# A change to a kernel

A Trainium2 kernel in raw Bass for eight cores. Each change is traced through the code before it is run; then its result is given, and at the end why.

## The inputs

From the reference program:

~~~python
kernel_name = 'mk_vit_tower_d2_tok_img768_r4_a6e4ff'
~~~

The reference program's inputs, by name, type and shape, before any split over the cores:

~~~text
x: float32 [32, 3, 96, 96]
L0_tok_W: float32 [192, 3, 16, 16]
L0_tok_b: float32 [192]
L0_attn_w_qkv: float32 [192, 576]
L0_attn_tab_vk: float32 [30, 16]
L0_attn_tab_hk: float32 [30, 16]
L0_attn_tab_vv: float32 [30, 16]
L0_attn_tab_hv: float32 [30, 16]
L0_attn_w_proj: float32 [192, 192]
L0_attn_b_proj: float32 [192]
L0_ffn_P: float32 [8, 192, 16]
L0_ffn_C: float32 [8, 64, 16]
L0_ffn_W1: float32 [8, 64, 16, 32]
L0_ffn_b1: float32 [8, 64, 32]
L0_ffn_W2: float32 [8, 64, 32, 16]
L0_ffn_b2: float32 [8, 64, 16]
L0_ffn_G1: float32 [128, 64]
L0_ffn_g1b: float32 [64]
L0_ffn_G2: float32 [64, 192]
L0_ffn_g2b: float32 [192]
L1_attn_norm_scale: float32 [192]
L1_attn_norm_bias: float32 [192]
L1_attn_W_attn: float32 [192, 576]
L1_attn_b_attn: float32 [576]
L1_attn_W_proj: float32 [192, 192]
L1_attn_b_proj: float32 [192]
L1_attn_sinks: float32 [12]
L1_attn_rezero: float32 [1]
L1_ffn_w_in: float32 [1024, 192]
L1_ffn_g_in: float32 [192]
L1_ffn_w_out: float32 [192, 512]
L1_ffn_g_out: float32 [512]
~~~

## The kernel

This version passes the check below. Parts that the changes do not touch are left out, as marked.

~~~python
import concourse.bass as bass
from concourse import mybir
from contextlib import ExitStack
F32, BF16 = mybir.dt.float32, mybir.dt.bfloat16
ACT, ALU, AX = mybir.ActivationFunctionType, mybir.AluOpType, mybir.AxisListType
CORES = 8
ALL_IMAGES, SIDE, PATCH = 32, 96, 16
IMAGES = ALL_IMAGES // CORES
GRID = SIDE // PATCH
TOK = GRID * GRID
NT = IMAGES * TOK
PER = 2
GROUPS = IMAGES // PER
GT = PER * TOK
E = 192
EC = E // 2
HEADS, HD = 12, 16
HP = 32
HG = HEADS // 4
QW = 64
NTW = (IMAGES - 1) * TOK + QW
PK = 3 * PATCH * PATCH // 128
ROWS, COLS = 7, 5
S_, R_, M_, H_, TOPK, G_ = 8, 16, 64, 32, 4, 64
CH = M_ * H_ // 128
UNITS = S_ * CH
HU = UNITS // 2
HELD = 96
W1_COLS = M_ * H_ + S_ * M_ * H_ // (S_ * R_)
EBLK = M_ // 32
FF = 512
LN_EPS, RMS_EPS, Q_EPS = 1e-5, 1e-6, 1e-5
NEG, TAKEN, SENTINEL = -1e30, -1e38, -3e38
ROUND = 1.5 * 2.0 ** 23
W_PARTS, Z_PARTS = (0, 1, 0, 1, 0, 2), (0, 0, 1, 1, 2, 0)
PRODUCTS = len(W_PARTS)
BIAS_ROW = R_ * PRODUCTS
STACK = BIAS_ROW + 3
MAIN, QUAD = 128, 32
LEFT = NT - MAIN
HALVES = 2
HH = S_ // HALVES
VH = HH + 1
W1_CHUNKS = 4
W_CHUNKS, W_CHUNK, W_FROM, W_AT = 4, 512, 8, 11
def spread(ap, axis, n):
    ap = ap.unsqueeze(axis)
    shape = list(ap.shape)
    shape[axis] = n
    return ap.to_broadcast(shape)
def group(p):
    return slice(p * GT, (p + 1) * GT)
def images(ap):
    return ap.rearrange("p (b t) -> p b t", t=TOK)
def out_quadrant(j):
    return 2 * (j % 2) + j // 2
def position_classes(ap):
    v = images(ap)
    grid = v[:, :, 1:TOK].rearrange("p b (r c) -> p b r c", c=COLS)
    return ([grid[:, :, r, :] for r in range(ROWS)] + [grid[:, :, :, c] for c in range(COLS)] + [v[:, :, 0:1]])
CLASSES = ROWS + COLS + 1
KEY_SLOTS = ROWS + 1
class LayerNorm:
    def __init__(self, nc, tag, sem, sb, ps, banks, ident, eps, src, xnT, scale=None, bias=None):
        self.eps = eps
        self.nc, self.ps, self.banks, self.ident, self.src, self.xnT = nc, ps, banks, ident, src, xnT
        self.scale, self.bias = scale, bias
        self.stats, self.mean_var = sb(f"{tag}_stats", [GT, GROUPS, 6]), sb(f"{tag}_mean_var", [GT, GROUPS, 2])
        self.rstd, self.xn = sb(f"{tag}_rstd", [GT, GROUPS]), sb(f"{tag}_xn", [GT, GROUPS, E])
        self.steps, self.rooted, self.inverted, self.normed = (sem(f"{tag}_{n}") for n in
                                                               ("steps", "rooted", "inverted", "normed"))
        self.turned, self.copied = sem(f"{tag}_turned"), sem(f"{tag}_copied")
    def token_stats(self, dve, ready, p):
        dve.wait_ge(ready, p + 1)
        self.nc.vector.bn_stats(self.stats[:, p, :], self.src[:, p, :]).then_inc(self.steps, 1)
    def token_mean_var(self, dve, p):
        dve.wait_ge(self.steps, 2 * p + 1)
        self.nc.vector.bn_aggr(self.mean_var[:, p, :], self.stats[:, p, :]).then_inc(self.steps, 1)
    def normalise(self, dve, p):
        dve.wait_ge(self.rooted, p + 1)
        self.nc.vector.reciprocal(self.rstd[:, p:p + 1], self.rstd[:, p:p + 1]).then_inc(self.inverted, 1)
        dve.wait_ge(self.inverted, p + 1)
        self.nc.vector.tensor_scalar(self.xn[:, p, :], self.src[:, p, :], self.mean_var[:, p, 0:1],
                                     self.rstd[:, p:p + 1], ALU.subtract, ALU.mult).then_inc(self.normed, 1)
    def vector(self, dve, ready, make):
        make(0)
        self.token_stats(dve, ready, 0)
        make(1)
        self.token_mean_var(dve, 0)
        dve.wait_ge(self.steps, 2)
        self.token_stats(dve, ready, 1)
        self.token_mean_var(dve, 1)
        for p in range(GROUPS):
            self.normalise(dve, p)
    def vector_one_by_one(self, dve, ready, make):
        for p in range(GROUPS):
            make(p)
            self.token_stats(dve, ready, p)
            self.token_mean_var(dve, p)
        for p in range(GROUPS):
            self.normalise(dve, p)
    def scalar_roots(self, act):
        for p in range(GROUPS):
            act.wait_ge(self.steps, 2 * p + 2)
            self.nc.scalar.activation(self.rstd[:, p:p + 1], self.mean_var[:, p, 1:2], ACT.Sqrt,
                                      bias=self.eps).then_inc(self.rooted, 1)
    def tensor(self, pe, p):
        pe.wait_ge(self.normed, p + 1)
        for a in range(2):
            last = self.nc.tensor.transpose(self.ps[0:EC, self.banks[p], a * GT:(a + 1) * GT],
                                            self.xn[:, p, a * EC:(a + 1) * EC], self.ident[0:GT, 0:GT])
        last.then_inc(self.turned, 1)
    def turned_rows(self, p):
        return self.ps[0:EC, self.banks[p], 0:2 * GT].rearrange("e (a t) -> e a t", a=2)
    def scalar(self, act, p):
        act.wait_ge(self.turned, p + 1)
        turned = self.turned_rows(p)
        if self.scale is None:
            self.nc.scalar.copy(self.xnT[0:EC, :, group(p)], turned).then_inc(self.copied, 1)
        else:
            for a in range(2):
                last = self.nc.scalar.activation(self.xnT[0:EC, a, group(p)], turned[:, a, :], ACT.Identity,
                                                 scale=self.scale[:, a:a + 1], bias=self.bias[:, a:a + 1])
            last.then_inc(self.copied, 1)
    def vector_out(self, dve, p):
        dve.wait_ge(self.turned, p + 1)
        for a in range(2):
            last = self.nc.vector.tensor_scalar(self.xnT[0:EC, a, group(p)], self.turned_rows(p)[:, a, :],
                                                self.scale[:, a:a + 1], self.bias[:, a:a + 1], ALU.mult, ALU.add)
        last.then_inc(self.copied, 1)
    def await_tokens(self, eng):
        eng.wait_ge(self.copied, GROUPS)
class Attention:
    GROUP_COLS = 128
    TURNED = ((4, 5), (7, 6))
    SUMS = ((0, 1), (2, 3))
    def __init__(self, nc, tag, sem, sb, ps, ident, QT, KT, va, UT, start, rows, sinks=None):
        self.nc, self.ps, self.ident, self.QT, self.KT, self.va, self.UT = nc, ps, ident, QT, KT, va, UT
        self.start, self.sinks = start, sinks
        self.keys = TOK if sinks is None else TOK + 1
        self.per = 1 if sinks is None else 2
        self.probs = [sb(f"{tag}_probs{p}", [128, HEADS * QW]) for p in range(GROUPS)]
        self.pt = [sb(f"{tag}_probs_by_key{p}", [128, HEADS // 2, 128]) for p in range(GROUPS)]
        self.top, self.den = sb(f"{tag}_row_max", [128, GROUPS, HEADS]), sb(f"{tag}_row_sum", [128, GROUPS, HEADS])
        self.inverse = sb(f"{tag}_sums_inverse", [128, GROUPS, HEADS])
        self.share, self.share_ready = sb(f"{tag}_share", [128, GROUPS, HG, 4, rows]), sem(f"{tag}_share")
        self.spread_done = sem(f"{tag}_shares_spread")
        self.cleared, self.scored, self.shifted = sem(f"{tag}_cleared"), sem(f"{tag}_scored"), sem(f"{tag}_shifted")
        self.steps, self.exp_ready = sem(f"{tag}_softmax_steps"), sem(f"{tag}_exp")
        self.turned, self.summed = sem(f"{tag}_turned"), sem(f"{tag}_summed")
        self.turned_copied = [sem(f"{tag}_turned_copied{p}") for p in range(GROUPS)]
        self.sums_copied = [sem(f"{tag}_sums_copied{p}") for p in range(GROUPS)] if sinks is None else None
        self.n = 0
    def gpsimd(self, pool):
        for p in range(GROUPS):
            self.nc.gpsimd.memset(self.probs[p][:, :].rearrange("q (h x) -> q h x", x=QW)[:, :, self.keys:QW],
                                  0.0).then_inc(self.cleared, 1)
        if self.sinks is not None:
            self.nc.gpsimd.memset(self.share[:, :, :, :, HD:], 0.0).then_inc(self.cleared, 1)
    def scores(self, pe, p):
        cols = p * self.GROUP_COLS
        if self.start is not None:
            for j in range(4):
                self.nc.tensor.matmul(self.ps[:, j, cols:cols + HG * TOK], self.start[0], self.start[1], start=True,
                                      stop=False, skip_group_check=True)
        for g in range(HG):
            for bb in range(PER):
                at = g * NT + (p * PER + bb) * TOK
                for j in range(4):
                    last = self.nc.tensor.matmul(
                        self.ps[QW * bb:QW * bb + TOK, j, cols + g * TOK:cols + (g + 1) * TOK],
                        self.QT[HP * j:HP * (j + 1), at:at + TOK], self.KT[HP * j:HP * (j + 1), at:at + TOK],
                        start=self.start is None, stop=True, skip_group_check=True)
        last.then_inc(self.scored, 1)
    def turn(self, pe, p):
        pe.wait_ge(self.cleared, GROUPS)
        pe.wait_ge(self.exp_ready, p + 1)
        for n in range(HEADS // 2):
            pair = self.probs[p][:, n * 128:(n + 1) * 128]
            out = self.ps[:, self.TURNED[p][n // 4], n % 4 * 128:(n % 4 + 1) * 128]
            last = self.nc.tensor.transpose(out, pair, self.ident[:, :])
            if n == 3:
                last.then_inc(self.turned, 1)
        last.then_inc(self.turned, 1)
    def weighted_sums(self, pe, p):
        pe.wait_ge(self.shifted, self.per * GROUPS)
        pe.wait_ge(self.turned_copied[p], 2)
        for g in range(HG):
            for bb in range(PER):
                for j in range(4):
                    row, jj, quad = QW * (j % 2), j // 2, HP * out_quadrant(j)
                    at = g * GT + bb * TOK
                    out = self.ps[quad:quad + HP, self.SUMS[p][j % 2], at:at + TOK]
                    last = self.nc.tensor.matmul(out, self.va[row:row + TOK, p * PER + bb, 2 * g + jj, :],
                                                 self.pt[p][row:row + TOK, 2 * g + jj, QW * bb:QW * bb + TOK],
                                                 start=True, stop=True)
        last.then_inc(self.summed, 1)
    def spread_shares(self, pe, p, out):
        pe.wait_ge(self.share_ready, p + 1)
        queries = self.ident[:, :].rearrange("q (b x) -> q b x", x=QW)[:, :, 0:TOK]
        for g in range(HG):
            last = self.nc.tensor.matmul(images(out(g)), self.share[:, p, g, :, :].rearrange("q j d -> q (j d)"), queries,
                                         start=True, stop=True)
        last.then_inc(self.spread_done, 1)
    def by_head(self, ap):
        return ap.rearrange("q (j g) -> q j g", j=4)
    def scores_of(self, p):
        cols = p * self.GROUP_COLS
        return self.ps[:, 0:4, cols:cols + HG * TOK].rearrange("q j (g k) -> q j g k", g=HG)
    def probs_of(self, p):
        return self.probs[p][:, :].rearrange("q (g j x) -> q j g x", j=4, g=HG)
    def shift(self, dve, p):
        nc, top = self.nc, self.top[:, p, :]
        dve.wait_ge(self.scored, GROUPS)
        nc.vector.reduce_max(self.by_head(top), self.scores_of(p), AX.X).then_inc(self.steps, 1)
        self.n += 1
        dve.wait_ge(self.steps, self.n)
        if self.sinks is not None:
            nc.vector.tensor_tensor(top, top, self.sinks[:, :], ALU.max).then_inc(self.steps, 1)
            self.n += 1
            dve.wait_ge(self.steps, self.n)
        nc.vector.tensor_tensor(self.probs_of(p)[:, :, :, 0:TOK], self.scores_of(p), spread(self.by_head(top), 3, TOK),
                                ALU.subtract).then_inc(self.shifted, 1)
        if self.sinks is not None:
            nc.vector.tensor_tensor(self.probs_of(p)[:, :, :, TOK], self.by_head(self.sinks), self.by_head(top),
                                    ALU.subtract).then_inc(self.shifted, 1)
    def scalar_exp(self, act, p):
        act.wait_ge(self.shifted, self.per * (p + 1))
        part = self.probs[p][:, :].rearrange("q (h x) -> q h x", x=QW)[:, :, 0:self.keys]
        self.nc.scalar.activation(part, part, ACT.Exp).then_inc(self.exp_ready, 1)
    def sum_up(self, dve, p):
        dve.wait_ge(self.exp_ready, p + 1)
        self.nc.vector.reduce_sum(self.by_head(self.den[:, p, :]), self.probs_of(p)[:, :, :, 0:self.keys], AX.X).then_inc(
            self.steps, 1)
        self.n += 1
        dve.wait_ge(self.steps, self.n)
        self.nc.vector.reciprocal(self.inverse[:, p, :].rearrange("q (g odd jj) -> q g jj odd", g=HG, odd=2),
                                  self.den[:, p, :].rearrange("q (jj odd g) -> q g jj odd", g=HG, odd=2)).then_inc(
            self.steps, 1)
        self.n += 1
        dve.wait_ge(self.steps, self.n)
        if self.sinks is not None:
            dve.wait_ge(self.cleared, GROUPS + 1)
        self.nc.vector.tensor_copy(self.share[:, p, :, :, 0:HD].rearrange("q g j d -> q (g j) d"),
                                   spread(self.inverse[:, p, :], 2, HD)).then_inc(self.share_ready, 1)
    def copy_turned(self, eng, copy, p, half):
        eng.wait_ge(self.turned, 2 * p + half + 1)
        first, last = 4 * half, (4, HEADS // 2)[half]
        copy(self.pt[p][:, first:last, :].rearrange("k n q -> k (n q)"),
             self.ps[:, self.TURNED[p][half], 0:(last - first) * 128]).then_inc(self.turned_copied[p], 1)
    def copy_sums(self, eng, copy, p, half):
        eng.wait_ge(self.summed, p + 1)
        rows = slice(64 * half, 64 * (half + 1))
        copy(self.UT[rows, :, group(p)], self.ps[rows, self.SUMS[p][half], 0:HG * GT].rearrange(
            "f (g q) -> f g q", g=HG)).then_inc(self.sums_copied[p], 1)
    def await_sums(self, eng, p):
        eng.wait_ge(self.sums_copied[p], 2)
def free_size(shape):
    n = 1
    for k in shape[1:]:
        n *= k
    return n
PACKS = {
# ... lines 264 to 276 left out
X_LOADS = [(0, 1), (1, 2), (2, 4), (4, PK)]
EARLY_PACKS = ("w1", "qkv0", "places0", "keys0", "sums0")
def program(nc, ins, shapes, ins_types, out):
    with ExitStack() as ctx:
        def sem(name):
            return ctx.enter_context(nc.semaphore(name))
        def allocator(stack):
            return lambda name, shape, dt=F32: stack.enter_context(nc.sbuf_tensor(name, shape, dt))
        sb, opening, closing = allocator(ctx), ExitStack(), ExitStack()
        early, late = allocator(opening), allocator(closing)
        ps = ctx.enter_context(nc.psum_tensor("banks", [128, 8, 512], F32))
        held, tiles, loaded = {}, {}, {}
# ... lines 289 to 307 left out
        def load(eng, pack):
            for tile, src in tiles[pack]:
                eng.dma_start(tile[:], src).then_inc(loaded[pack], 16)
        def await_pack(eng, pack):
            eng.wait_ge(loaded[pack], 16 * len(tiles[pack]))
# ... lines 313 to 315 left out
        ident = held["ident"]
# ... lines 317 to 321 left out
        w_sums, all_ones = sb("w_sums", [128, 2, W_CHUNKS]), sb("all_ones", [128, 128])
# ... lines 323 to 337 left out
        WT = S_ // 2
# ... lines 339 to 367 left out
        base_ready, k0_ready, v0_ready = sem("q0_scaled"), sem("k0_ready"), sem("v0_ready")
# ... lines 369 to 375 left out
        attn0 = Attention(nc, "a0", sem, early, ps, ident, QT0, KT0, va0, UT0, None, HD)
        opening.close()
        ctx.enter_context(closing)
        W = M_ + TOPK
# ... lines 380 to 383 left out
        w_rest = late("weight_rest", [128, HALVES, VH * M_])
        w_parts = late("weight_parts", [128, HALVES, VH * EBLK, 3, 32], BF16)
        xnT2 = late("xnT2_and_ones", [EC + 1, 2, NTW])
        QT1, KT1 = late("QT1", [128, HG * NT]), late("KT1", [128, HG * NT])
        k1_roped = late("k1_roped_parts", [128, HG * NT])
        va1 = late("va1", [128, IMAGES, HEADS // 2, HP])
        norm2 = LayerNorm(nc, "ln2", sem, late, ps, (3, 4), ident, held["eps"][0:GT, 0:1], h2, xnT2[:, :, 0:NT], held["norm_scale"],
                          held["norm_bias"])
        attn1 = Attention(nc, "a1", sem, late, ps, ident, QT1, KT1, va1, None,
                          (held["identb"][:, :], held["mask1"][:, :]), HP, held["sinks"])
        hiding = ExitStack()
        hidden = allocator(hiding)("hidden", [128, HELD * NT])
        q1_done, k1_done, v1_done = sem("q1_product"), sem("k1_product"), sem("v1_product")
        q1_ready, k1_parts, k1_folded, k1_ready, v1_ready = (sem("q1_ready"), sem("k1_parts"), sem("k1_folded"),
                                                             sem("k1_ready"), sem("v1_ready"))
        out1_done = sem("out1_product")
        hiding.close()
        OT1, share1 = late("OT1", [128, HG, NT]), late("share1", [128, GROUPS, HG * GT])
        share1_ready, o1_ready = sem("share1_ready"), sem("o1_ready")
# ... lines 403 to 422 left out
        def head_columns(bank, rows=128):
            return ps[0:rows, bank, 0:HG * NT]
        def q_of_group(ap, p):
            return ap.rearrange("f (g b t) -> f g b t", g=HG, t=TOK)[:, :, PER * p:PER * (p + 1), :]
        def unit(u):
            half, rest = divmod(u, HU)
            row, rest = divmod(rest, EBLK * HH)
            blk, j = divmod(rest, HH)
            return half, j, row + 8 * blk, row
        def triple(t):
            return range(3 * t, min(3 * t + 3, UNITS))
        TRIPLES = -(-UNITS // 3)
        def sextet(i):
            return range(6 * i, min(6 * i + 6, UNITS))
        SEXTETS = -(-UNITS // 6)
        def at_unit(u):
            return u % HELD * NT
        def triples_of(i):
            return (sextet(i)[-1]) // 3 + 1
        def turned_parts(bank):
            return ps[0:96, bank, :].bitcast(BF16)[:, 0:VH * MAIN].rearrange("m (j t) -> m j t", t=MAIN)
        def turned_weights(bank):
            return ps[:, bank, VH * MAIN // 2:VH * MAIN // 2 + NT]
        WEIGHT_CHUNKS = [(k, c) for k, n in enumerate((2 * 2 * FF, 4 * E)) for c in range(-(-n // W_CHUNK))]
        def weight_totals():
            return ps[:, pair_of_sextet(W_AT), 512 - 2 * W_CHUNKS:512]
        def stay_warm(n, bank):
            for _ in range(n):
                nc.tensor.matmul(ps[:, bank, :], zeros[:, 0:128], zeros[:, :], start=True, stop=True)
        HALF = HH * M_
        SBANK = (6, 7)
        PAIR = (3, 5)
        ROUTE1 = 4
        def pair_of_half(h):
            return PAIR[(0, 1 + ROUTE1)[h] % 2]
        def pair_of_sextet(i):
            return PAIR[(1 + i if i < ROUTE1 else 2 + i) % 2]
        def by_block(ap):
            return ap.rearrange("t (n m) -> t n m", m=32)
        def weights_flat(h):
            return by_block(ex[:, h, :, :].rearrange("t s m -> t (s m)"))
        def cut_weights(eng, ops, h):
            parts, left = w_parts[:, h, :, :, :], by_block(w_rest[:, h, :])
            eng.wait_ge(weighed, h + 1)
            ops.tensor_copy(parts[:, :, 0, :], weights_flat(h)).then_inc(w_cut[h], 1)
            eng.wait_ge(w_cut[h], 1)
            ops.tensor_tensor(left, weights_flat(h), parts[:, :, 0, :], ALU.subtract).then_inc(w_cut[h], 1)
            eng.wait_ge(w_cut[h], 2)
            ops.tensor_copy(parts[:, :, 1, :], left).then_inc(w_cut[h], 1)
            eng.wait_ge(w_cut[h], 3)
            ops.tensor_tensor(parts[:, :, 2, :], left, parts[:, :, 1, :], ALU.subtract).then_inc(w_cut[h], 1)
        def copy_parts(copy, h, blk):
            own = g_stack[:, HH * (EBLK * h + blk):HH * (EBLK * h + blk + 1), :]
            parts = turned_parts(pair_of_half(h) + blk)
            copy(own[:, :, 0:MAIN], parts[:, 0:HH, :]).then_inc(g_copied[h], 1)
            copy(own[:, :, MAIN:NT], parts[:, HH, :].rearrange("m (j t) -> m j t", t=QUAD)[:, :, 0:LEFT]).then_inc(
                g_copied[h], 1)
        def preload(function, column):
            nc.scalar.activation(act_junk[0:1, column:column + 1], zeros[0:1, 0:1], function)
        VBANK = 6
        def bank_bf16(rows, bank, width):
            return ps[0:rows, bank, :].bitcast(BF16)[:, 0:width]
        def load_x(eng, k):
            lo, hi = X_LOADS[k]
            eng.dma_start(emb[:, lo:hi, :], ins["emb"][:, lo:hi, :]).then_inc(emb_loaded[k], 16)
        with nc.Block() as block:
# ... lines 489 to 495 left out
                def part_stacked(n):
                    sp.wait_ge(w1_cut, (1, 3, 4)[n])
                    for k, part in enumerate(W_PARTS):
                        if part == n:
                            sp.dma_start(w_stack[k:BIAS_ROW:PRODUCTS, :, :],
                                         w1_parts[n][:, 0:M_ * H_]).then_inc(w1_stacked, 16)
                    sp.dma_start(w_stack[BIAS_ROW + n:BIAS_ROW + n + 1, :, :],
                                 w1_parts[n][:, M_ * H_:W1_COLS]).then_inc(w1_stacked, 16)
# ... lines 504 to 515 left out
            def _(pe):
# ... lines 517 to 532 left out
                stay_warm(4, 7)
                pe.wait_ge(norm0.steps, 4)
                stay_warm(4, 7)
                await_pack(pe, "first")
# ... lines 537 to 551 left out
                def values(xnT, step, w, done):
                    for b in range(IMAGES):
                        for odd in range(2):
                            for a in range(2):
                                last = nc.tensor.matmul(
                                    ps[QW * odd:QW * (odd + 1), VBANK, b * EC:(b + 1) * EC], xnT[:, a, b * step:b * step + QW],
                                    w[:, a, odd * EC:(odd + 1) * EC], start=a == 0, stop=a == 1)
                    last.then_inc(done, 1)
                def by_classes(matrices, src, bank, done):
                    out = head_columns(bank, matrices.shape[2])
                    for n, (cols, to) in enumerate(zip(position_classes(src), position_classes(out))):
                        last = nc.tensor.matmul(to, matrices[:, n, :], cols, start=n == 0, stop=n == CLASSES - 1,
                                                skip_group_check=True)
                    last.then_inc(done, 1)
# ... lines 566 to 575 left out
                            if i == len(sides[side]) - 1:
                                last.then_inc((q0_classed, q0_by_column)[side], 1)
                stay_warm(3, 2)
                pe.wait_ge(k0_ready, 1)
                pe.wait_ge(q0_ready, 1)
                attn0.scores(pe, 0)
                pe.wait_ge(q0_ready, 2)
                attn0.scores(pe, 1)
                values(xnT0, TOK, held["wv0"], v0_done)
                pe.wait_ge(attn0.shifted, 1)
                stay_warm(2, 7)
                attn0.turn(pe, 0)
                stay_warm(2, 7)
                pe.wait_ge(v0_ready, 1)
                attn0.turn(pe, 1)
                for p in range(GROUPS):
                    attn0.weighted_sums(pe, p)
                    stay_warm(2, (4, 7)[p])
                for p in range(GROUPS):
                    attn0.spread_shares(pe, p, lambda g: ps[0:4 * HD, 4, g * NT + p * GT:g * NT + (p + 1) * GT])
                await_pack(pe, "sums0")
                for p in range(GROUPS):
                    attn0.await_sums(pe, p)
                by_classes(held["value_classes"], UT0[:, :, :].rearrange("p g t -> p (g t)"), 0, o0_classed)
                def project_out(p, w, src, done):
                    for g in range(HG):
                        last = nc.tensor.matmul(ps[0:GT, 1 + p, 0:E], src[:, g, group(p)], w[:, g, :], start=g == 0,
                                                stop=g == HG - 1)
                    last.then_inc(done, 1)
# ... lines 605 to 644 left out
                            last = nc.tensor.transpose(to[:, j, :], parts, held["identb"][:, :])
# ... lines 646 to 663 left out
                def first(t):
                    if t == 2:
                        pe.wait_ge(z_copied, 2)
                    if t >= 3:
                        pe.wait_ge(gelu_done, t - 2)
                    for u in triple(t):
                        half, j, c, _ = unit(u)
                        s = HH * half + j
                        last = nc.tensor.matmul(ps[:, t % 3, (u % 3) * NT:(u % 3 + 1) * NT],
                                                w_stack[:, s, c * 128:(c + 1) * 128], z_stack[:, s, :], start=True,
                                                stop=True)
                    last.then_inc(h_done, 1)
                def spread_weights(i):
# ... lines 677 to 682 left out
                    if i >= 2 and i != ROUTE1 + 1:
                        pe.wait_ge(mult_done, i - 1 if i < ROUTE1 else i if i == ROUTE1 else i - 1)
                    if i == W_AT:
                        pe.wait_ge(w_measured, len(WEIGHT_CHUNKS))
# ... lines 687 to 750 left out
                for p in range(GROUPS):
                    nc.tensor.matmul(ps[0:GT, 1 + p, 0:E], gated[:, group(p)], held["G2"][:, :], start=True,
                                     stop=True).then_inc(g2_done, 1)
                stay_warm(11, 7)
                for p in range(GROUPS):
# ... lines 756 to 759 left out
                for bank, w, done in ((5, "wk1", k1_done), (6, "wq1", q1_done)):
                    for g in range(HG):
                        for a in range(2):
                            last = nc.tensor.matmul(ps[:, bank, g * NT:(g + 1) * NT], held[w][:, a, g, :],
                                                    xnT2[:, a, 0:NT], start=a == 0, stop=a == 1)
                    last.then_inc(done, 1)
                pe.wait_ge(k1_parts, 1)
                nc.tensor.matmul(head_columns(4), held["fold"][:, :], k1_roped[:, :], start=True, stop=True).then_inc(
                    k1_folded, 1)
                stay_warm(3, 7)
                pe.wait_ge(q1_ready, 1)
                pe.wait_ge(k1_ready, 1)
                attn1.scores(pe, 0)
                attn1.scores(pe, 1)
                values(xnT2, TOK, held["wv1"], v1_done)
                pe.wait_ge(attn1.shifted, 1)
                stay_warm(3, 7)
                attn1.turn(pe, 0)
                stay_warm(2, 7)
# ... lines 779 to 820 left out
            def _(act):
# ... lines 822 to 830 left out
                act.wait_ge(q0_done, 1)
                nc.scalar.mul(base[:, :], head_columns(4), HD ** -0.5).then_inc(base_ready, 1)
                act.wait_ge(q0_by_column, 1)
                for p in range(GROUPS):
                    nc.scalar.copy(q_of_group(QT0[:, :], p), q_of_group(head_columns(7), p)).then_inc(q0_halved, 1)
                def copy_values(va, done, ready):
                    act.wait_ge(done, 1)
                    nc.scalar.copy(va[:, :, :, 0:HD], ps[:, VBANK, 0:IMAGES * EC].rearrange(
                        "k (b h d) -> k b h d", b=IMAGES, d=HD)).then_inc(ready, 1)
                attn0.scalar_exp(act, 0)
                act.wait_ge(va0_started, 1)
                copy_values(va0, v0_done, v0_ready)
                attn0.scalar_exp(act, 1)
                attn0.copy_turned(act, nc.scalar.copy, 0, 1)
                attn0.copy_turned(act, nc.scalar.copy, 1, 1)
                attn0.copy_sums(act, nc.scalar.copy, 0, 0)
                attn0.copy_sums(act, nc.scalar.copy, 0, 1)
                attn0.copy_sums(act, nc.scalar.copy, 1, 0)
                act.wait_ge(attn0.spread_done, GROUPS)
                nc.scalar.copy(share0[:, :, :].rearrange("f g t -> f (g t)"), head_columns(4)[0:4 * HD, :]).then_inc(
                    share0_ready, 1)
                preload(ACT.Sqrt, 7)
# ... lines 853 to 860 left out
                def copy_z(half):
                    act.wait_ge(z_stacked, half + 1)
                    banks = slice(2 * half, 2 * half + 2)
                    nc.scalar.copy(z_stack[0:BIAS_ROW, :, :].rearrange("k (q s) t -> k q (s t)", s=2)[:, banks, :],
                                   ps[0:BIAS_ROW, banks, 0:2 * NT]).then_inc(z_copied, 1)
# ... lines 866 to 910 left out
                for p in range(GROUPS):
                    act.wait_ge(attn1.spread_done, p + 1)
                    nc.scalar.copy(share1[:, p, :], ps[:, 4 + p, 0:HG * GT]).then_inc(share1_ready, 1)
                preload(ACT.Sqrt, 4)
# ... lines 915 to 919 left out
                def copy_x(p):
                    act.wait_ge(x_turned, p + 1)
                    nc.scalar.copy(xqT[p][:, :], bank_bf16(EC, 2 + p, 2 * GT)).then_inc(x_copied, 1)
                def silu(p):
                    act.wait_ge(up_done, 2 * p + 1)
                    act.wait_ge(units_ready, 1)
                    nc.scalar.activation(sil[:, p, :], ps[0:GT, 5 + 2 * p, :], ACT.Silu,
                                         scale=f_dq[:, p:p + 1]).then_inc(silu_ready, 1)
                def squares(p):
                    act.wait_ge(y_ready, p + 1)
                    nc.scalar.activation(sil[:, p, :], y[:, p, :], ACT.Square, accum_out=y_ss[:, p:p + 1]).then_inc(
                        y_squared, 1)
# ... lines 932 to 945 left out
            def _(dve):
# ... lines 947 to 950 left out
                def embedded(p):
                    dve.wait_ge(tok_done, p + 1)
                    nc.vector.tensor_tensor(h0[:, p, :], ps[0:GT, p, 0:E], held["tok_b"][:, :], ALU.add).then_inc(
                        h0_ready, 1)
# ... lines 955 to 957 left out
                nc.vector.tensor_tensor(images(KT0[:, :]), images(head_columns(5)),
                                        spread(held["kconst"][:, :], 1, HG * IMAGES), ALU.add).then_inc(k0_ready, 1)
                dve.wait_ge(q0_classed, 1)
                for p in range(GROUPS):
# ... lines 962 to 977 left out
                def attended(p):
                    dve.wait_ge(out0_done, p + 1)
                    nc.vector.tensor_tensor(h1[:, p, :], ps[0:GT, 1 + p, 0:E], hb0[:, p, :], ALU.add).then_inc(h1_ready, 1)
# ... lines 981 to 988 left out
                dve.wait_ge(z_cut, 1)
                nc.vector.tensor_tensor(z_rest[:, :], zT[:, 0:NT], z_parts[0][:, :], ALU.subtract).then_inc(z_cut, 1)
                dve.wait_ge(z_cut, 2)
                nc.vector.tensor_copy(z_parts[1][:, :], z_rest[:, :]).then_inc(z_cut, 1)
                dve.wait_ge(z_cut, 3)
                nc.vector.tensor_tensor(z_parts[2][:, :], z_rest[:, :], z_parts[1][:, :], ALU.subtract).then_inc(z_cut, 1)
                def find_best(h):
                    dve.wait_ge(e_copied, h + 1)
                    for s in range(VH):
                        last = nc.vector.max(best[:, h, s, :], sc[:, h, s, 0:M_])
                    last.then_inc(best_ready, 1)
                def centre_best(h):
                    dve.wait_ge(best_ready, h + 1)
                    nc.vector.tensor_tensor(best_exp[:, h, :, :], best[:, h, :, 0:TOPK],
                                            spread(best[:, h, :, 0], 2, TOPK), ALU.subtract).then_inc(best_centred, 1)
                    nc.vector.tensor_copy(wanted[:, h, :, 0:TOPK], best[:, h, :, 0:TOPK]).then_inc(wanted_ready, 1)
                def mark(h):
                    dve.wait_ge(wanted_ready, h + 1)
                    for s in range(VH):
                        last = nc.vector.match_replace(marked[:, h, s, :], wanted[:, h, s, :], sc[:, h, s, :], 2 * TAKEN)
                    last.then_inc(marked_ready, 1)
                def shares(h):
                    dve.wait_ge(best_exp_ready, h + 1)
                    nc.vector.reduce_sum(total[:, h, :], best_exp[:, h, :, :], AX.X).then_inc(share_steps, 1)
                    dve.wait_ge(share_steps, 2 * h + 1)
                    nc.vector.reciprocal(total[:, h, :], total[:, h, :]).then_inc(share_steps, 1)
                def weigh(h):
                    dve.wait_ge(e_shared, h + 1)
                    dve.wait_ge(marked_ready, h + 1)
                    nc.vector.scalar_tensor_tensor(ex[:, h, :, :], marked[:, h, :, 0:M_], TAKEN, ex[:, h, :, :],
                                                   ALU.is_lt, ALU.mult).then_inc(weighed, 1)
                def copy_weights(h):
                    dve.wait_ge(g_turned, h + 1)
                    bank = pair_of_half(h)
                    for blk in range(EBLK if h else 1):
                        copy_parts(nc.vector.tensor_copy, h, blk)
                    for q in range(HH // 2):
                        if q == 1 and h == 0:
                            dve.wait_ge(g_copied[h], 2 * EBLK)
                        last = nc.vector.tensor_copy(wt[:, 2 * h + q, :], turned_weights(bank + q))
                    last.then_inc(wt_copied, 1)
# ... lines 1030 to 1041 left out
                for i in range(SEXTETS):
# ... lines 1043 to 1051 left out
                    if i == W_AT + 1:
                        dve.wait_ge(w_scaled, 1)
                        for k, size in enumerate((E * 2 * FF, E * FF)):
                            nc.vector.tensor_scalar(w_step[:, k:k + 1], w_total[:, k:k + 1], 1.0 / size, Q_EPS, ALU.mult,
                                                    ALU.max).then_inc(w_scaled, 1)
                    if i == W_AT + 2:
                        dve.wait_ge(w_scaled, 3)
                        nc.vector.reciprocal(w_inv[:, :], w_step[:, :]).then_inc(w_scaled, 1)
                        nc.vector.tensor_scalar(w_unit[:, :], w_step[:, :], 1.0 / 127.0, None, ALU.mult).then_inc(w_scaled, 1)
                    own = hidden[:, at_unit(6 * i):at_unit(6 * i) + len(units) * NT].rearrange("p (b n) -> p b n", b=wide[0])
                    nc.vector.tensor_tensor(own, own, ps[:, pair_of_sextet(i):pair_of_sextet(i) + wide[0], 0:wide[1]],
# ... lines 1063 to 1067 left out
                def expert_layer_added(p):
                    dve.wait_ge(g2_done, p + 1)
                    nc.vector.tensor_tensor(h2[:, p, :], ps[0:GT, 1 + p, 0:E], hb1[:, p, :], ALU.add).then_inc(
                        h2_ready, 1)
# ... lines 1072 to 1076 left out
                nc.vector.tensor_tensor(images(k1_roped[:, :]), images(head_columns(5)),
                                        spread(held["rope_k"][:, :], 1, HG * IMAGES), ALU.mult).then_inc(k1_parts, 1)
                dve.wait_ge(q1_done, 1)
                nc.vector.tensor_tensor(images(QT1[:, :]), images(head_columns(6)),
                                        spread(held["rope_q"][:, :], 1, HG * IMAGES), ALU.mult).then_inc(q1_ready, 1)
                def attended_again(p):
                    dve.wait_ge(biases_added, 3)
                    dve.wait_ge(out1_done, p + 1)
                    nc.vector.scalar_tensor_tensor(h3[:, p, :], ps[0:GT, 1 + p, 0:E], held["rezero"][0:GT, :], hb2[:, p, :],
                                                   ALU.mult, ALU.add).then_inc(h3_ready, 1)
                    dve.wait_ge(h3_ready, p + 1)
                    nc.vector.bn_stats(f_stats[:, p, :], h3[:, p, :]).then_inc(f_measured, 1)
                def gained(p):
                    dve.wait_ge(f_measured, 2 * p + 1)
                    nc.vector.bn_aggr(f_mv[:, p, :], f_stats[:, p, :]).then_inc(f_measured, 1)
                    dve.wait_ge(f_measured, 2 * p + 2)
                    nc.vector.scalar_tensor_tensor(xg[:, p, :], h3[:, p, :], f_mv[:, p, 0:1], held["gb_in"][0:GT, :],
                                                   ALU.subtract, ALU.mult).then_inc(x_gained, 1)
                    dve.wait_ge(x_gained, p + 1)
                    nc.vector.tensor_reduce(f_amax[:, p:p + 1], xg[:, p, :], AX.X, ALU.max,
                                            apply_absolute_value=True).then_inc(x_steps, 1)
                def shared_out(p):
                    dve.wait_ge(attn1.summed, p + 1)
                    dve.wait_ge(share1_ready, p + 1)
                    for half in range(2):
                        rows = slice(64 * half, 64 * (half + 1))
                        nc.vector.tensor_tensor(OT1[rows, :, group(p)], ps[rows, attn1.SUMS[p][half], 0:HG * GT].rearrange(
                            "f (g q) -> f g q", g=HG), share1[rows, p, :].rearrange("f (g q) -> f g q", g=HG),
                                                ALU.mult).then_inc(o1_ready, 1)
# ... lines 1106 to 1116 left out
                def greatest(root, amax, inverse, steps, n):
                    nc.vector.scalar_tensor_tensor(amax[:, :], root[:, :], Q_EPS, amax[:, :], ALU.mult,
                                                   ALU.max).then_inc(steps, 1)
                    dve.wait_ge(steps, n + 1)
                    nc.vector.reciprocal(inverse[:, :], amax[:, :]).then_inc(steps, 1)
                    nc.vector.reciprocal(root[:, :], root[:, :]).then_inc(steps, 1)
                    dve.wait_ge(steps, n + 2)
                    return n + 3
                def quantise(p, src, inverse, dst, steps, n, done):
                    nc.vector.tensor_scalar(src[:, p, :], src[:, p, :], inverse[:, p:p + 1], 127.0, ALU.mult,
                                            ALU.mult).then_inc(steps, 1)
                    dve.wait_ge(steps, n + 1)
                    nc.vector.tensor_scalar(src[:, p, :], src[:, p, :], ROUND, ROUND + 127.0, ALU.add,
                                            ALU.min).then_inc(steps, 1)
                    dve.wait_ge(steps, n + 2)
                    nc.vector.tensor_scalar(dst[:, p, :], src[:, p, :], ROUND - 128.0, ROUND, ALU.max,
                                            ALU.subtract).then_inc(done, 1)
                    return n + 2
                def value_of_step(root, amax, w, dq, steps, n):
                    dve.wait_ge(steps, n)
                    nc.vector.scalar_tensor_tensor(dq[:, :], amax[:, :], w_unit[0:GT, w:w + 1], root[:, :], ALU.mult,
                                                   ALU.mult).then_inc(units_ready, 1)
# ... lines 1139 to 1145 left out
                def gate(p):
                    dve.wait_ge(units_ready, 1)
                    dve.wait_ge(silu_ready, p + 1)
                    dve.wait_ge(up_done, 2 * p + 2)
                    nc.vector.scalar_tensor_tensor(y[:, p, :], ps[0:GT, 4 + 2 * p, :], f_dq[:, p:p + 1], sil[:, p, :],
                                                   ALU.mult, ALU.mult).then_inc(y_ready, 1)
                def greatest_gained(p):
                    nc.vector.tensor_reduce(y_amax[:, p:p + 1], yg[:, p, :], AX.X, ALU.max,
                                            apply_absolute_value=True).then_inc(y_steps, 1)
                gate(0)
                gate(1)
# ... lines 1157 to 1174 left out
            def _(pool):
                nc.gpsimd.memset(xnT0[:, :, NT:NTW], 0.0).then_inc(pads0, 1)
                attn0.gpsimd(pool)
                nc.gpsimd.memset(w_sums[:, :, :], 0.0).then_inc(sums_cleared, 1)
                nc.gpsimd.memset(all_ones[:, :], 1.0).then_inc(sums_cleared, 1)
                def add_bias(dst, src, ready, bias):
                    pool.wait_ge(ready, GROUPS)
                    nc.gpsimd.tensor_tensor(dst[:, :, :], src[:, :, :], spread(bias, 1, GROUPS), ALU.add).then_inc(
                        biases_added, 1)
                nc.gpsimd.memset(zT[:, NT:MAIN + QUAD], 0.0).then_inc(z_padded, 1)
# ... lines 1185 to 1191 left out
                nc.gpsimd.tensor_copy(va0[:, :, :, :].rearrange("k b h d -> k (b h) d"),
                                      spread(held["v_start0"], 1, IMAGES * HEADS // 2)).then_inc(va0_started, 1)
                pool.wait_ge(w1_cut, 1)
                for cols in quarters:
# ... lines 1196 to 1207 left out
                def centre(h):
                    pool.wait_ge(e_copied, h + 1)
                    pool.wait_ge(best_ready, h + 1)
                    nc.gpsimd.tensor_tensor(ex[:, h, :, :], sc[:, h, :, 0:M_], spread(best[:, h, :, 0], 2, M_),
                                            ALU.subtract).then_inc(e_centred, 1)
                def share_out(h):
                    pool.wait_ge(e_exp, h + 1)
                    pool.wait_ge(share_steps, 2 * h + 2)
                    nc.gpsimd.tensor_tensor(ex[:, h, :, :], ex[:, h, :, :], spread(total[:, h, :], 2, M_),
                                            ALU.mult).then_inc(e_shared, 1)
# ... lines 1218 to 1230 left out
                for k, w in enumerate((held["w_in"], held["w_out"])):
                    nc.gpsimd.tensor_scalar(w, w, w_inv[0:w.shape[0], k:k + 1], ROUND, ALU.mult, ALU.add).then_inc(
                        w_rounded, 1)
                    pool.wait_ge(w_rounded, 3 * k + 1)
                    nc.gpsimd.tensor_scalar(w, w, ROUND + 1.0, ROUND - 1.0, ALU.min, ALU.max).then_inc(w_rounded, 1)
                    pool.wait_ge(w_rounded, 3 * k + 2)
                    nc.gpsimd.tensor_scalar(w_q[k][:], w, ROUND, None, ALU.subtract).then_inc(w_rounded, 1)
                pool.wait_ge(scaled_bias_ready, 1)
                add_bias(hb2, h2, h2_ready, scaled_bias[:, :])
                pool.wait_ge(y_ready, 1)
                nc.gpsimd.tensor_tensor(yg[:, 0, :], y[:, 0, :], held["gb_out"][0:GT, :], ALU.mult).then_inc(y0_gained, 1)
def laid_out(x, x_own, np, bf16):
# ... lines 1243 to 1249 left out
    def by_token(v):
        return np.broadcast_to(v, (GT, v.shape[-1]))
# ... lines 1252 to 1254 left out
    def rows(w):
        return w.reshape(2, EC, -1).transpose(1, 0, 2)
    def by_head(w):
        p = z(w.shape[0], HEADS, HP)
        p[:, :, :w.shape[1] // HEADS] = w.reshape(w.shape[0], HEADS, -1)
        return rows(p.reshape(w.shape[0], -1)).reshape(EC, 2, HG, 128)
    def even_then_odd(w):
        return w.reshape(w.shape[0], HG, 2, 2, HD).transpose(0, 3, 1, 2, 4).reshape(w.shape[0], E)
    def by_head_rows(w):
        p = z(HG, 4, HP, E)
        for j in range(4):
            p[:, out_quadrant(j), :HD] = w.reshape(HG, 4, HD, E)[:, j]
        return p.transpose(1, 2, 0, 3).reshape(128, HG, E)
# ... lines 1268 to 1279 left out
        def fill(n, tab, count, base, k):
            idx = [0 if k == count or j == count else min(max(j - k, -MAXREL), MAXREL) + MAXREL + 1
                   for j in range(count + 1)]
            for h in range(4):
                if value_side:
                    m[n, h, base:base + count + 1, h, :HD] = tab[idx]
                else:
                    m[n, h, :HD, h, base:base + count + 1] = tab[idx].T
# ... lines 1288 to 1298 left out
    keys, halves = classes(a["L0_attn_tab_vk"], a["L0_attn_tab_hk"], False), z(2, 64, KEY_SLOTS, 4, HP)
# ... lines 1300 to 1313 left out
    C = z(S_, R_, S_, M_)
# ... lines 1315 to 1340 left out
    def with_bias(chunks, bias):
        p = z(EC + 1, *chunks.shape[1:])
        p[:EC] = chunks
        p[EC, 0] = bias
        return p
    def rotary(w, bias):
        def pairs(v):
            v = v.reshape(v.shape[0], HEADS, HD)
            return np.concatenate([v, v[:, :, other]], axis=2).reshape(v.shape[0], -1)
        return with_bias(by_head(pairs(w)), pairs(bias[None, :]).reshape(HG, 128))
# ... lines 1351 to 1353 left out
    rope = z(4, 2, HD, TOK)
    freqs = (1.0 / np.float32(10000.0) ** (np.arange(0, HD, 2, dtype=f) / np.float32(HD))).astype(f)
    ang = np.outer(np.arange(TOK, dtype=f), freqs).astype(f)
    for d in range(HD):
        rope[:, 0, d, :] = np.cos(ang[:, d // 2])
        rope[:, 1, d, :] = np.sin(ang[:, d // 2]) * f(1 if d % 2 else -1)
    out["rope_k"] = rope.reshape(128, TOK)
    out["rope_q"] = (rope * f(HD ** -0.5)).reshape(128, TOK)
    out["fold"] = np.kron(np.eye(4, dtype=f), np.kron(np.ones((2, 2), f), np.eye(HD, dtype=f)))
    m1 = z(2, QW, HG, TOK)
    m1[:, :TOK] = np.where(np.arange(TOK)[None, :] <= np.arange(TOK)[:, None], 0, NEG)[:, None, :]
    out["mask1"] = m1.reshape(128, -1).astype(bf16)
    out["sinks"] = np.broadcast_to(a["L1_attn_sinks"].reshape(HG, 4).T.reshape(1, HEADS), (128, HEADS))
    out["norm_scale"] = a["L1_attn_norm_scale"].reshape(2, EC).T
    out["norm_bias"] = a["L1_attn_norm_bias"].reshape(2, EC).T
    out["rezero"] = np.broadcast_to(a["L1_attn_rezero"].reshape(1, 1), (128, 1))
    out["gb_in"] = np.broadcast_to(a["L1_ffn_g_in"], (128, E))
    out["gb_out"] = np.broadcast_to(a["L1_ffn_g_out"], (128, FF))
    out["w_in"] = rows(a["L1_ffn_w_in"].T)
    out["w_out"] = a["L1_ffn_w_out"].T.reshape(4, 128, E).transpose(1, 0, 2)
    return out
def packed(arrays, np):
    out = {}
    for pack, names in PACKS.items():
# ... lines 1378 to 1389 left out
def kernel(**inputs):
# ... lines 1391 to 1398 left out
    for core in range(CORES):
# ... lines 1400 to 1404 left out
    for name, a in packed(views, _np).items():
        args[name] = nc.dram_tensor(f"in_{name}_dram", a.shape, _mybir.dt.from_np(a.dtype), kind="ExternalInput").ap()
    out = nc.dram_tensor("out_0_dram", (NT, E), F32, kind="ExternalOutput").ap()
# ... lines 1408 to 1411 left out
~~~

## The check

Each version is built for the chip and then run in the instruction-level simulator with its race detector on. The run must end, and the outputs must be finite and agree with the reference within bounds. A version can fail by a data race, a semaphore race, a deadlock, NaN or inf, wrong values, a read of memory that it has not written, or a refusal by the build. The simulator fills memory that was never written with NaN and refuses most reads of bytes that still belong to an earlier tile.

## Change 1, to the kernel above

~~~diff
--- before.py
+++ after.py
@@ -138,7 +138,6 @@
         self.nc, self.ps, self.ident, self.QT, self.KT, self.va, self.UT = nc, ps, ident, QT, KT, va, UT
         self.start, self.sinks = start, sinks
         self.keys = TOK if sinks is None else TOK + 1
-        self.per = 1 if sinks is None else 2
         self.probs = [sb(f"{tag}_probs{p}", [128, HEADS * QW]) for p in range(GROUPS)]
         self.pt = [sb(f"{tag}_probs_by_key{p}", [128, HEADS // 2, 128]) for p in range(GROUPS)]
         self.top, self.den = sb(f"{tag}_row_max", [128, GROUPS, HEADS]), sb(f"{tag}_row_sum", [128, GROUPS, HEADS])
@@ -157,18 +156,23 @@
                                   0.0).then_inc(self.cleared, 1)
         if self.sinks is not None:
             self.nc.gpsimd.memset(self.share[:, :, :, :, HD:], 0.0).then_inc(self.cleared, 1)
+    def start_scores(self, pe):
+        ident, mask, ones = self.start
+        for j in range(4):
+            to = self.ps[:, j, 0:GROUPS * self.GROUP_COLS].rearrange("q (p x) -> q p x", p=GROUPS)
+            self.nc.tensor.matmul(to[:, :, 0:HG * self.keys], ident, spread(mask, 1, GROUPS), start=True, stop=False,
+                                  skip_group_check=True)
+            self.nc.tensor.matmul(to[:, :, TOK:HG * self.keys:self.keys], ones,
+                                  spread(self.sinks[0:1, j * HG:(j + 1) * HG], 1, GROUPS), start=False, stop=False,
+                                  skip_group_check=True)
     def scores(self, pe, p):
         cols = p * self.GROUP_COLS
-        if self.start is not None:
-            for j in range(4):
-                self.nc.tensor.matmul(self.ps[:, j, cols:cols + HG * TOK], self.start[0], self.start[1], start=True,
-                                      stop=False, skip_group_check=True)
         for g in range(HG):
             for bb in range(PER):
                 at = g * NT + (p * PER + bb) * TOK
                 for j in range(4):
                     last = self.nc.tensor.matmul(
-                        self.ps[QW * bb:QW * bb + TOK, j, cols + g * TOK:cols + (g + 1) * TOK],
+                        self.ps[QW * bb:QW * bb + TOK, j, cols + g * self.keys:cols + g * self.keys + TOK],
                         self.QT[HP * j:HP * (j + 1), at:at + TOK], self.KT[HP * j:HP * (j + 1), at:at + TOK],
                         start=self.start is None, stop=True, skip_group_check=True)
         last.then_inc(self.scored, 1)
@@ -183,7 +187,7 @@
                 last.then_inc(self.turned, 1)
         last.then_inc(self.turned, 1)
     def weighted_sums(self, pe, p):
-        pe.wait_ge(self.shifted, self.per * GROUPS)
+        pe.wait_ge(self.shifted, GROUPS)
         pe.wait_ge(self.turned_copied[p], 2)
         for g in range(HG):
             for bb in range(PER):
@@ -206,7 +210,7 @@
         return ap.rearrange("q (j g) -> q j g", j=4)
     def scores_of(self, p):
         cols = p * self.GROUP_COLS
-        return self.ps[:, 0:4, cols:cols + HG * TOK].rearrange("q j (g k) -> q j g k", g=HG)
+        return self.ps[:, 0:4, cols:cols + HG * self.keys].rearrange("q j (g k) -> q j g k", g=HG)
     def probs_of(self, p):
         return self.probs[p][:, :].rearrange("q (g j x) -> q j g x", j=4, g=HG)
     def shift(self, dve, p):
@@ -215,17 +219,10 @@
         nc.vector.reduce_max(self.by_head(top), self.scores_of(p), AX.X).then_inc(self.steps, 1)
         self.n += 1
         dve.wait_ge(self.steps, self.n)
-        if self.sinks is not None:
-            nc.vector.tensor_tensor(top, top, self.sinks[:, :], ALU.max).then_inc(self.steps, 1)
-            self.n += 1
-            dve.wait_ge(self.steps, self.n)
-        nc.vector.tensor_tensor(self.probs_of(p)[:, :, :, 0:TOK], self.scores_of(p), spread(self.by_head(top), 3, TOK),
-                                ALU.subtract).then_inc(self.shifted, 1)
-        if self.sinks is not None:
-            nc.vector.tensor_tensor(self.probs_of(p)[:, :, :, TOK], self.by_head(self.sinks), self.by_head(top),
-                                    ALU.subtract).then_inc(self.shifted, 1)
+        nc.vector.tensor_tensor(self.probs_of(p)[:, :, :, 0:self.keys], self.scores_of(p),
+                                spread(self.by_head(top), 3, self.keys), ALU.subtract).then_inc(self.shifted, 1)
     def scalar_exp(self, act, p):
-        act.wait_ge(self.shifted, self.per * (p + 1))
+        act.wait_ge(self.shifted, p + 1)
         part = self.probs[p][:, :].rearrange("q (h x) -> q h x", x=QW)[:, :, 0:self.keys]
         self.nc.scalar.activation(part, part, ACT.Exp).then_inc(self.exp_ready, 1)
     def sum_up(self, dve, p):
@@ -390,7 +387,7 @@
         norm2 = LayerNorm(nc, "ln2", sem, late, ps, (3, 4), ident, held["eps"][0:GT, 0:1], h2, xnT2[:, :, 0:NT], held["norm_scale"],
                           held["norm_bias"])
         attn1 = Attention(nc, "a1", sem, late, ps, ident, QT1, KT1, va1, None,
-                          (held["identb"][:, :], held["mask1"][:, :]), HP, held["sinks"])
+                          (held["identb"][:, :], held["mask1"][:, :], all_ones[0:1, :]), HP, held["sinks"])
         hiding = ExitStack()
         hidden = allocator(hiding)("hidden", [128, HELD * NT])
         q1_done, k1_done, v1_done = sem("q1_product"), sem("k1_product"), sem("v1_product")
@@ -582,12 +579,14 @@
                 pe.wait_ge(q0_ready, 2)
                 attn0.scores(pe, 1)
                 values(xnT0, TOK, held["wv0"], v0_done)
+                stay_warm(3, 7)
                 pe.wait_ge(attn0.shifted, 1)
-                stay_warm(2, 7)
+                stay_warm(3, 7)
+                pe.wait_ge(v0_ready, 1)
                 attn0.turn(pe, 0)
-                stay_warm(2, 7)
-                pe.wait_ge(v0_ready, 1)
                 attn0.turn(pe, 1)
+                pe.wait_ge(attn0.shifted, GROUPS)
+                stay_warm(2, 1)
                 for p in range(GROUPS):
                     attn0.weighted_sums(pe, p)
                     stay_warm(2, (4, 7)[p])
@@ -766,7 +765,8 @@
                 pe.wait_ge(k1_parts, 1)
                 nc.tensor.matmul(head_columns(4), held["fold"][:, :], k1_roped[:, :], start=True, stop=True).then_inc(
                     k1_folded, 1)
-                stay_warm(3, 7)
+                attn1.start_scores(pe)
+                stay_warm(1, 7)
                 pe.wait_ge(q1_ready, 1)
                 pe.wait_ge(k1_ready, 1)
                 attn1.scores(pe, 0)
@@ -837,9 +837,9 @@
                     act.wait_ge(done, 1)
                     nc.scalar.copy(va[:, :, :, 0:HD], ps[:, VBANK, 0:IMAGES * EC].rearrange(
                         "k (b h d) -> k b h d", b=IMAGES, d=HD)).then_inc(ready, 1)
-                attn0.scalar_exp(act, 0)
                 act.wait_ge(va0_started, 1)
                 copy_values(va0, v0_done, v0_ready)
+                attn0.scalar_exp(act, 0)
                 attn0.scalar_exp(act, 1)
                 attn0.copy_turned(act, nc.scalar.copy, 0, 1)
                 attn0.copy_turned(act, nc.scalar.copy, 1, 1)
@@ -1360,8 +1360,8 @@
     out["rope_k"] = rope.reshape(128, TOK)
     out["rope_q"] = (rope * f(HD ** -0.5)).reshape(128, TOK)
     out["fold"] = np.kron(np.eye(4, dtype=f), np.kron(np.ones((2, 2), f), np.eye(HD, dtype=f)))
-    m1 = z(2, QW, HG, TOK)
-    m1[:, :TOK] = np.where(np.arange(TOK)[None, :] <= np.arange(TOK)[:, None], 0, NEG)[:, None, :]
+    m1 = z(2, QW, HG, TOK + 1)
+    m1[:, :TOK, :, :TOK] = np.where(np.arange(TOK)[None, :] <= np.arange(TOK)[:, None], 0, NEG)[:, None, :]
     out["mask1"] = m1.reshape(128, -1).astype(bf16)
     out["sinks"] = np.broadcast_to(a["L1_attn_sinks"].reshape(HG, 4).T.reshape(1, HEADS), (128, HEADS))
     out["norm_scale"] = a["L1_attn_norm_scale"].reshape(2, EC).T
~~~

### Trace

1. The hunks, in order.
 - `self.per` is removed.
 - New `start_scores` writes PSUM banks 0-3 with a mask matmul and a sink matmul. `scores` loses its mask matmuls and steps by `self.keys`.
 - `weighted_sums` waits `shifted >= GROUPS`.
 - `scores_of` is widened to `HG * self.keys`.
 - `shift` drops the sink max and the second sink subtract. `scalar_exp` waits `p + 1`.
 - `attn1` receives `all_ones[0:1, :]` as a third start item.
 - The first attention's PE order changes: `stay_warm(3, 7)` twice, `v0_ready` before both turns, and a `shifted` wait with `stay_warm(2, 1)` before the sums.
 - The second attention's PE issues `attn1.start_scores(pe)` before the `q1_ready` and `k1_ready` waits.
 - On ACT, `copy_values` moves ahead of `scalar_exp(act, 0)`.
 - On the host, `mask1` becomes [128, 111].

2. Shapes of `start_scores`. TOK = 36, so keys = 37 and HG * keys = 111, below GROUP_COLS = 128. `to` is [128, 2, 128], and its slice [128, 2, 111] is 222 columns reaching column 238 of 512, inside one bank. The mask is [128, 111], spread on axis 1 to [128, 2, 111], so the shapes agree. The sink output `TOK:111:37` names columns 36, 73 and 110, giving [128, 2, 3]. The moving side is [1, 3] spread to [1, 2, 3], and the stationary side is [1, 128], so K = 1 and M = 128. Both operands of the sink matmul are F32 (`all_ones` by the default dtype) and start at partition 0. The mask pair is bf16 with bf16. No illegal operand appears.

3. Does the accumulation hold? For j = 0 the mask matmul has `start=True` over 128 partitions. By the Trainium skill's page on PSUM, it clears the bank's bits over the written quadrants, then sets those of its columns. The sink matmul has `start=False`, so at columns 36, 73, 110 and 164, 201, 238 it adds the sink to a mask value of 0. The host writes NEG only in `m1[:, :TOK, :, :TOK]`, so the sink column is 0. `scores` then adds at `cols + g * 37`: for p = 0 columns 0, 37 and 74; for p = 1 columns 128, 165 and 202. Each run is 36 wide and stops before its sink column. No second `start=True` touches these banks before the reads. The values hold.

4. Is the sink order right? The host makes `reshape(HG, 4).T.reshape(1, HEADS)`, so head column j * 3 + g holds (j, g). The slice `j * HG:(j + 1) * HG` gives g = 0, 1, 2 for bank j. `by_head` uses "(j g)", which agrees. Rows 36-63 of each half hold 0 from the mask plus the sink, which is finite.

5. `shift` with 37 keys. `reduce_max` includes the sink column, so it equals the old max with the sink. The subtract writes `probs_of(p)[:, :, :, 0:37]`, covering the old column TOK. Both reads take one PSUM tensor each. `self.n` now advances once in `shift`, matching one `steps` increment. The wait after `reduce_max` remains and covers the read of `top`. Attention 0 has keys = 36, and its addresses are unchanged.

6. `shifted` counts. Each p now increments once, reaching 2 in all. `scalar_exp` waits 1 then 2, and `weighted_sums` waits 2. The PE's direct waits are 1 and `GROUPS`. No printed wait exceeds 2. Lines 779 to 820 are left out and cannot be tested. `self.per` has no printed reader left.

7. Do banks 0-3 still have readers when `start_scores` issues? It no longer stands behind `q1_ready` and `k1_ready`.
 - Banks 1 and 2 held the expert output, read by `expert_layer_added` on DVE with `h2_ready`, from which `norm2` derives `xnT2`.
 - Bank 3 was a `norm2` turn bank, whose reader writes `xnT2`.
 - The K and Q products read `xnT2`, and `pe.wait_ge(k1_parts, 1)` stands before the fold. `k1_parts` follows the K product and those DVE reads.
 - Bank 0 was last used by the G1 product, whose gelu result `gated` feeds the product into banks 1 and 2.
 - The reads still open, `q1_ready` and `k1_ready`, concern banks 6, 5 and 4.
 No collision in banks 0-3.

8. Could the K = 1 matmul and the row-tiled scores collide in one bank? The PSUM page names two TensorE writes from different row tiles into one bank and quadrant. The last sink write of bank 3 is followed by a 128-row `stay_warm(1, 7)` and then by waits for `q1_ready` and `k1_ready`. The sink writes have M = 128 and the score writes M = 36, so the two are not of one tiling mode. The difference in mode closes this for the printed schedule.

9. Who fills the new PE operands? `all_ones` is memset by Pool with `sums_cleared`. Its earlier consumer seems to be the weight totals at `W_AT`, behind `w_measured`, but that part of `spread_weights` is left out. `held["sinks"]` was read only by DVE before. Its pack membership and the PE's `await_pack` lines are left out (lines 264 to 276 and 756 to 759). The transfer was needed on DVE and is started by load code; an edge through `k1_parts` is possible where `rope_k` shares the pack. This stays the one unresolved dependency.

10. Does the odd mask width matter? 111 bf16 columns are 222 bytes per partition. The Trainium skill's SBUF page asks only for element alignment, so a neighbour at 2 bytes past a word is legal. `packed` and `hold` are partly left out.

11. First attention, PE. `stay_warm(3, 7)` after `values` writes bank 7 before any `shifted` wait. Bank 7's reader is the ACT copy into QT0 with `q0_halved`. `pe.wait_ge(q0_ready, 2)` precedes `attn0.scores(pe, 1)`, and Q is final only after both halves are added, in partly unseen DVE lines. Bank 7's next writer is `turn(pe, 1)`, on the same engine. `stay_warm(2, 1)` overwrites score bank 1 only after `attn0.shifted >= 2`, when DVE has read both groups. `weighted_sums` then restarts bank 1 with `start=True`.

12. Deadlock in the new order? PE finishes `values` without waiting on ACT exp, so `v0_done` = 1. ACT waits `va0_started`, which Pool raises from a copy of `v_start0`, then `v0_done`, and raises `v0_ready`. DVE shifts after `scored` = 2. ACT then does exp 0 and exp 1, PE does turn 0 and turn 1, and ACT copies with `turned` at 2 and 4. No printed line closes a cycle. Bank 6 is written by turn 1 only after `v0_ready`.

13. Forecast. The riskiest new access is PE's early write of banks 0-3, closed by `pe.wait_ge(k1_parts, 1)` together with the `xnT2` dependency. What remains is whether the sinks pack is ordered before PE's read, which no printed line contradicts. A pass is the likelier result.

Verdict before the run: it passes the check (chance of passing: 80 in 100).

### Result

The version passed the check. It also gave the right result on a Trainium2 chip.

## Why change 1 passed

A near version failed with a data race:

~~~text
PsumBankConflict: PSUM bank conflict (core 0): PE WRITE(banks) and the earlier Activation READ(banks) both use PSUM bank 6, partitions 0-31, and nothing orders them: the earlier instruction is Activation instruction #14 and engine PE is only synchronized with Activation instructions through #13.
Prior Instruction I-1225 : ACT TensorCopy wait:S[v0_product]>=1 out=[dt.float32@va0_set:[[768, 128], [32, 24], [1, 16]]] in=[dt.float32@banks_set+3072:[[4096, 128], [1, 384]]]  update:S[v0_ready]++1
[cut]
~~~

From that version to this one:

~~~diff
--- before.py
+++ after.py
@@ -159,10 +159,11 @@
     def start_scores(self, pe):
         ident, mask, ones = self.start
-        for p in range(GROUPS):
-            for j in range(4):
-                to = self.scores_of(p)[:, j, :, :]
-                self.nc.tensor.matmul(to, ident, mask, start=True, stop=False, skip_group_check=True)
-                self.nc.tensor.matmul(to[:, :, TOK], ones, self.sinks[0:1, j * HG:(j + 1) * HG], start=False, stop=False,
-                                      skip_group_check=True)
+        for j in range(4):
+            to = self.ps[:, j, 0:GROUPS * self.GROUP_COLS].rearrange("q (p x) -> q p x", p=GROUPS)
+            self.nc.tensor.matmul(to[:, :, 0:HG * self.keys], ident, spread(mask, 1, GROUPS), start=True, stop=False,
+                                  skip_group_check=True)
+            self.nc.tensor.matmul(to[:, :, TOK:HG * self.keys:self.keys], ones,
+                                  spread(self.sinks[0:1, j * HG:(j + 1) * HG], 1, GROUPS), start=False, stop=False,
+                                  skip_group_check=True)
     def scores(self, pe, p):
         cols = p * self.GROUP_COLS
@@ -582,8 +583,9 @@
                 pe.wait_ge(attn0.shifted, 1)
                 stay_warm(3, 7)
+                pe.wait_ge(v0_ready, 1)
                 attn0.turn(pe, 0)
                 attn0.turn(pe, 1)
+                pe.wait_ge(attn0.shifted, GROUPS)
                 stay_warm(2, 1)
-                pe.wait_ge(v0_ready, 1)
                 for p in range(GROUPS):
                     attn0.weighted_sums(pe, p)
@@ -836,8 +838,8 @@
                     nc.scalar.copy(va[:, :, :, 0:HD], ps[:, VBANK, 0:IMAGES * EC].rearrange(
                         "k (b h d) -> k b h d", b=IMAGES, d=HD)).then_inc(ready, 1)
+                act.wait_ge(va0_started, 1)
+                copy_values(va0, v0_done, v0_ready)
                 attn0.scalar_exp(act, 0)
                 attn0.scalar_exp(act, 1)
-                act.wait_ge(va0_started, 1)
-                copy_values(va0, v0_done, v0_ready)
                 attn0.copy_turned(act, nc.scalar.copy, 0, 1)
                 attn0.copy_turned(act, nc.scalar.copy, 1, 1)
~~~

In `copy_values`, ACT reads bank 6: `VBANK = 6`, 384 columns from element 3072 = 6 × 512. The second turn reuses that bank, since `TURNED = ((4, 5), (7, 6))` sends its pairs n = 4 and 5 there. The copy must therefore finish before `attn0.turn(pe, 1)`.

In the near version ACT issued both exps first and the copy after them. PE ran both turns before `pe.wait_ge(v0_ready, 1)`. From ACT, turn 1 waits only for `exp_ready` at 2, the second exp. The message says the same: PE is synchronised through ACT #13, the copy is #14, and bank 6 conflicts. The part shown prints no id for the PE write, but in PE's printed order the only write of bank 6 after a wait on the second exp and before the `v0_ready` wait is turn 1's.

Here `pe.wait_ge(v0_ready, 1)` stands before both turns, and the copy carries that increment. ACT also issues the copy before the exps. The earlier passing kernel had the v0 wait between the turns, ahead of turn 1.

The added `attn0.shifted` wait covers bank 1, which the message does not name; turn 1's `exp_ready` wait already implied it through ACT.

The `start_scores` hunk mends a separate fault that the message does not report. In the near version the mask matmul of group 1 has `start=True` in the same bank after that of group 0, so it clears the written bits of group 0's columns, and group 0's scores would then overwrite the mask instead of adding to it. Here one mask matmul per bank covers both groups, which is what step 3 checks with "No second `start=True`".

The rule is in the skill's PSUM page: two engines on one bank and quadrant must be ordered, reads included. The message applies it.

The trace in hindsight. The deciding line is the last of step 12: bank 6 "is written by turn 1 only after `v0_ready`". Step 13 instead called the write of banks 0-3 the riskiest access; the near run failed at bank 6.

Step 11 is false in "Bank 7's next writer is `turn(pe, 1)`": after the first `stay_warm(3, 7)` comes the second. Both are on PE, so nothing changes.

Step 7 is also loose in counting bank 5 among the reads still open: its printed read, into `k1_roped`, carries `k1_parts`, which PE has already waited for. The conclusion for banks 0-3 is unaffected.

Step 8 weighed sink against score writes and did not examine the mask matmul with K = 128 directly followed by the K = 1 sink matmul in the same bank; the chip run gave right values.

Steps 7, 9 and 11 rested partly on left-out lines: earlier bank users, the sinks pack, `all_ones` and Q's second half. The result settles those doubts for this version.

To carry over. When a PE wait or an ACT copy is moved in a kernel that reuses PSUM banks, list each later writer of the copied bank and check that the wait before it reaches the copy itself, not merely an earlier instruction of the same engine.
